# Start of the layer pipeline: where TensorE waits for the prepared weights before the first layer-0 group

A Trainium2 kernel in raw Bass, reviewed for correctness before it was run.

## The reference

~~~python
import numpy as np
import jax
import jax.numpy as jnp
def _softmax(x, axis=-1):
    return jax.nn.softmax(x, axis=axis)
def _gelu(x):
    return jax.nn.gelu(x, approximate=True)
def _silu(x):
    return jax.nn.silu(x)
def _sigmoid(x):
    return jax.nn.sigmoid(x)
def _layernorm(x, axis=-1, eps=1e-05):
    m = jnp.mean(x, axis=axis, keepdims=True)
    v = jnp.var(x, axis=axis, keepdims=True)
    return (x - m) / jnp.sqrt(v + eps)
def _scatter_add(tgt, idx, src, axis=0):
    return tgt.at[idx].add(src)
def _segment_sum(src, seg, n):
    return jax.ops.segment_sum(src, seg, n)
kernel_name = 'mk_adj_resnorm_d4_adj_r2_63b20f'
def setup_inputs(seed: int=0):
    np.random.seed(seed)
    _w = jnp.asarray
    def _rec_inputs():
        import jax
        import jax.numpy as jnp
        _gk = jax.random.key(seed)
        x = -0.0005207 + 1.001 * jax.random.normal(jax.random.fold_in(_gk, 1), (64, 128, 128), jnp.float32)
        _a = jax.random.bernoulli(jax.random.fold_in(_gk, 2), 0.125, (64, 128, 128))
        _a = jnp.logical_or(_a, jnp.swapaxes(_a, -1, -2))
        _a = jnp.logical_or(_a, jnp.eye(128, dtype=bool))
        _af = _a.astype(jnp.float32)
        _af = _af * jax.random.uniform(jax.random.fold_in(_gk, 3), (64, 128, 128), jnp.float32, 0.05, 1)
        adj = _af
        return (x, adj)
    x, adj = _rec_inputs()
    def _L0_gnn_setup():
        import jax, jax.numpy as jnp
        import numpy as np
        key = jax.random.key(seed)
        k1, k2, k3, k4 = jax.random.split(key, 4)
        B, N, D = (8, 1024, 128)
        embeddings = jax.random.normal(k1, (B, N, D), dtype=jnp.float32)
        adjacency_matrix = jax.random.uniform(k2, (B, N, N), dtype=jnp.float32)
        cost_matrix = jax.random.uniform(k3, (B, N, N), dtype=jnp.float32)
        W = jax.random.normal(k4, (D, 2 * D), dtype=jnp.float32) * (1.0 / np.sqrt(2 * D))
        b = jnp.zeros((D,), dtype=jnp.float32)
        return {'embeddings': embeddings, 'adjacency_matrix': adjacency_matrix, 'cost_matrix': cost_matrix, 'W': W, 'b': b}
    _L0_gnn_all = _L0_gnn_setup()
    _L0_gnn_in = {k: v for k, v in _L0_gnn_all.items() if k in ('W', 'b')}
    del _L0_gnn_all
    def _L1_gnn_setup():
        import jax, jax.numpy as jnp
        import numpy as np
        NEG_SLOPE = 0.2
        key = jax.random.key(seed)
        k1, k2, k3, k4 = jax.random.split(key, 4)
        B, n, d_in, d_out = (8, 1024, 128, 128)
        x = jax.random.normal(k1, (B, n, d_in), dtype=jnp.float32)
        adj = jax.random.uniform(k2, (B, n, n), dtype=jnp.float32)
        W = jax.random.normal(k3, (d_in, d_out), dtype=jnp.float32) * np.sqrt(2.0 / (d_in + d_out))
        a = jax.random.normal(k4, (2 * d_out,), dtype=jnp.float32) * np.sqrt(2.0 / (2 * d_out + 1))
        return {'x': x, 'adj': adj, 'W': W, 'a': a}
    _L1_gnn_all = _L1_gnn_setup()
    _L1_gnn_in = {k: v for k, v in _L1_gnn_all.items() if k in ('W', 'a')}
    del _L1_gnn_all
    def _L2_gnn_setup():
        import jax, jax.numpy as jnp
        import numpy as np
        key = jax.random.key(seed)
        k1, k2, k3 = jax.random.split(key, 3)
        B, N, Din, Dout = (8, 2048, 128, 128)
        x = jax.random.normal(k1, (B, N, Din), dtype=jnp.float32)
        adj = jax.random.uniform(k2, (B, N, N), dtype=jnp.float32)
        limit = float(np.sqrt(6.0 / (Din + Dout)))
        weight = jax.random.uniform(k3, (Din, Dout), dtype=jnp.float32, minval=-limit, maxval=limit)
        bias = jnp.zeros((Dout,), dtype=jnp.float32)
        return {'x': x, 'adj': adj, 'weight': weight, 'bias': bias}
    _L2_gnn_all = _L2_gnn_setup()
    _L2_gnn_in = {k: v for k, v in _L2_gnn_all.items() if k in ('weight', 'bias')}
    del _L2_gnn_all
    def _L3_gnn_setup():
        import jax, jax.numpy as jnp
        import numpy as np
        B, S, H, HID = (1, 512, 128, 128)
        LN_EPS = 1e-05
        def _layernorm(y, gamma, beta):
            mu = jnp.mean(y, axis=-1, keepdims=True)
            var = jnp.mean(jnp.square(y - mu), axis=-1, keepdims=True)
            return (y - mu) * jax.lax.rsqrt(var + LN_EPS) * gamma + beta
        key = jax.random.key(seed)
        ks = jax.random.split(key, 8)
        x = jax.random.normal(ks[0], (B, S, H), dtype=jnp.float32)
        adj = jax.random.uniform(ks[1], (B, S, S), dtype=jnp.float32)
        W1 = jax.random.normal(ks[2], (2 * H, HID), dtype=jnp.float32) / np.sqrt(2 * H)
        b1 = jnp.zeros((HID,), dtype=jnp.float32)
        W2 = jax.random.normal(ks[3], (HID, HID), dtype=jnp.float32) / np.sqrt(HID)
        b2 = jnp.zeros((HID,), dtype=jnp.float32)
        gamma = jnp.ones((HID,), dtype=jnp.float32)
        beta = jnp.zeros((HID,), dtype=jnp.float32)
        return {'x': x, 'adj': adj, 'W1': W1, 'b1': b1, 'W2': W2, 'b2': b2, 'gamma': gamma, 'beta': beta}
    _L3_gnn_all = _L3_gnn_setup()
    _L3_gnn_in = {k: v for k, v in _L3_gnn_all.items() if k in ('W1', 'b1', 'W2', 'b2', 'gamma', 'beta')}
    del _L3_gnn_all
    return {'x': x, 'adj': adj, 'L0_gnn_W': _L0_gnn_in['W'], 'L0_gnn_b': _L0_gnn_in['b'], 'L1_gnn_W': _L1_gnn_in['W'], 'L1_gnn_a': _L1_gnn_in['a'], 'L2_gnn_weight': _L2_gnn_in['weight'], 'L2_gnn_bias': _L2_gnn_in['bias'], 'L3_gnn_W1': _L3_gnn_in['W1'], 'L3_gnn_b1': _L3_gnn_in['b1'], 'L3_gnn_W2': _L3_gnn_in['W2'], 'L3_gnn_b2': _L3_gnn_in['b2'], 'L3_gnn_gamma': _L3_gnn_in['gamma'], 'L3_gnn_beta': _L3_gnn_in['beta']}
def reference(x, adj, L0_gnn_W, L0_gnn_b, L1_gnn_W, L1_gnn_a, L2_gnn_weight, L2_gnn_bias, L3_gnn_W1, L3_gnn_b1, L3_gnn_W2, L3_gnn_b2, L3_gnn_gamma, L3_gnn_beta):
    import jax
    import jax.numpy as jnp
    def _L0_gnn_ref(embeddings, adjacency_matrix, cost_matrix, W, b):
        import jax, jax.numpy as jnp
        import numpy as np
        degree = adjacency_matrix.sum(axis=-1)[:, :, None]
        sum_neighbors = jnp.einsum('bid,bij->bjd', embeddings, cost_matrix) / degree
        concatenated = jnp.concatenate([embeddings, sum_neighbors], axis=-1)
        out = jnp.einsum('bnk,dk->bnd', concatenated, W) + b
        return jax.nn.relu(out)
    def _L1_gnn_ref(x, adj, W, a):
        import jax, jax.numpy as jnp
        import numpy as np
        NEG_SLOPE = 0.2
        d_out = W.shape[1]
        h = jnp.einsum('bni,io->bno', x, W)
        x_weighted = jnp.einsum('bnm,bmo->bno', adj, h)
        a_src, a_dst = (a[:d_out], a[d_out:])
        s_i = h @ a_src
        s_j = h @ a_dst
        e = jax.nn.leaky_relu(s_i[:, :, None] + s_j[:, None, :], NEG_SLOPE)
        alpha = jax.nn.softmax(e, axis=2)
        out = jnp.einsum('bnm,bmo->bno', alpha, h) + x_weighted
        return jax.nn.leaky_relu(out, NEG_SLOPE)
    def _L2_gnn_ref(x, adj, weight, bias):
        import jax, jax.numpy as jnp
        import numpy as np
        B, N, _ = x.shape
        adj = adj + jnp.eye(N, dtype=adj.dtype)[None]
        degree = adj.sum(axis=2)
        d_inv_sqrt = degree ** (-0.5)
        d_inv_sqrt = jnp.where(jnp.isinf(d_inv_sqrt), 0.0, d_inv_sqrt)
        adj_norm = d_inv_sqrt[:, :, None] * adj * d_inv_sqrt[:, None, :]
        support = jnp.einsum('bnd,de->bne', x, weight)
        out = jnp.einsum('bnm,bme->bne', adj_norm, support) + bias
        return out
    def _L3_gnn_ref(x, adj, W1, b1, W2, b2, gamma, beta):
        import jax, jax.numpy as jnp
        import numpy as np
        B, S, H, HID = (1, 512, 128, 128)
        LN_EPS = 1e-05
        def _layernorm(y, gamma, beta):
            mu = jnp.mean(y, axis=-1, keepdims=True)
            var = jnp.mean(jnp.square(y - mu), axis=-1, keepdims=True)
            return (y - mu) * jax.lax.rsqrt(var + LN_EPS) * gamma + beta
        hi = jnp.einsum('bsh,hk->bsk', x, W1[:H])
        hj = jnp.einsum('bsh,hk->bsk', x, W1[H:])
        h = jax.nn.relu(hi[:, :, None, :] + hj[:, None, :, :] + b1)
        y = jnp.einsum('bijk,kl->bijl', h, W2) + b2
        y = _layernorm(y, gamma, beta)
        out = jnp.einsum('bij,bijh->bih', adj, y)
        return out
    x = _layernorm(x + _L0_gnn_ref(x, adj, adj, L0_gnn_W, L0_gnn_b), axis=-1)
    x = _layernorm(x + _L1_gnn_ref(x, adj, L1_gnn_W, L1_gnn_a), axis=-1)
    x = _layernorm(x + _L2_gnn_ref(x, adj, L2_gnn_weight, L2_gnn_bias), axis=-1)
    x = _layernorm(x + _L3_gnn_ref(x, adj, L3_gnn_W1, L3_gnn_b1, L3_gnn_W2, L3_gnn_b2, L3_gnn_gamma, L3_gnn_beta), axis=-1)
    return x
_drawn_inputs = setup_inputs
def setup_inputs(seed=0):
    import zlib
    import numpy as np
    out = dict(_drawn_inputs(seed))
    spreads = {'L0_gnn_b': (0.0, 0.1),
     'L2_gnn_bias': (0.0, 0.1),
     'L3_gnn_b1': (0.0, 0.1),
     'L3_gnn_b2': (0.0, 0.1),
     'L3_gnn_gamma': (1.0, 0.2),
     'L3_gnn_beta': (0.0, 0.1)}
    factors = {}
    for name, (base, spread) in spreads.items():
        noise = np.random.default_rng([zlib.crc32(name.encode()), seed]).standard_normal(out[name].shape)
        drawn = base * np.exp(spread * noise) if base else spread * noise
        out[name] = jnp.asarray(drawn.astype(out[name].dtype))
    for name, factor in factors.items():
        out[name] = (out[name] * factor).astype(out[name].dtype)
    return out
~~~

## The kernel before

This version passed the check below.

Parts that the change does not touch are left out, as marked.

~~~python
from contextlib import ExitStack
import concourse.bass as bass
from concourse import mybir
F32 = mybir.dt.float32
BF16 = mybir.dt.bfloat16
ALU = mybir.AluOpType
ACT = mybir.ActivationFunctionType
AX = mybir.AxisListType
EPS = 1e-5
SLOPE = 0.2
def graph_layers_kernel(nc, x, adj, w0, b0, w1, a1, w2, b2, e_w1, e_b1, e_w2, e_b2, e_gamma, e_beta, out):
    GRAPHS, N, D = x.shape
    P = 128
    assert N == P and D == P
    G = 4
    GROUPS = GRAPHS // G
    GW = G * P
    J = 16
    CHUNKS = P // J
    BANK = 4
    BANKS = J // BANK
    PIECE = 8
    PIECES = P // PIECE
    PER = J // PIECE
    WIDE = 8
    REDUCE_AT = 10
    INVERT_AT = 12
    WEIGH_AT = 14
    HR = 4
    AHEAD = 2
    with ExitStack() as ctx:
        def sb(name, shape, dt=F32):
            return ctx.enter_context(nc.sbuf_tensor(name, shape, dt))
        def sem(name):
            return ctx.enter_context(nc.semaphore(name))
# ... lines 36 to 50 left out
        e_b1_sb = sb("e_b1_sb", [P, 1])
        e_w2_sb = sb("e_w2_sb", [P, P])
        w2c = sb("w2c", [P, P])
        rowB = sb("rowB", [P, 2, P])
        rowH = sb("rowH", [P, 3, 2, P], BF16)
        bias16 = sb("bias16", [P, 2, BANK, P], BF16)
        gammaB = sb("gammaB", [P, P])
        betaB = sb("betaB", [P, P])
        mean_c = sb("mean_c", [P, 2])
        eps_c = sb("eps_c", [P, 1])
        half_c = sb("half_c", [P, G])
        hid = sb("hid", [P, HR, PIECE, P])
        xq = sb("xq", [P, G, P])
        adjq = sb("adjq", [P, G, P])
        xT = hid[:, 0, 0:G, :]
        proj = sb("proj", [P, G, P])
        y0 = sb("y0", [P, G, P])
        x1T = sb("x1T", [P, G, P])
        h1 = sb("h1", [P, G, P])
        att = sb("att", [P, G, P])
        attT = sb("attT", [P, G, P])
        y1 = sb("y1", [P, G, P])
        x2T = sb("x2T", [P, G, P])
        adjr = sb("adjr", [P, G, P])
        adjT = sb("adjT", [P, G, P])
        supp = sb("supp", [P, G, P])
        y2 = sb("y2", [P, G, P])
        x2b = sb("x2b", [P, G, P])
        x3T = sb("x3T", [P, G, P])
        deg = sb("deg", [P, GRAPHS])
        rdeg = sb("rdeg", [P, G])
        dis = sb("dis", [P, GRAPHS])
        dtmp = sb("dtmp", [P, 3, G])
        soft = sb("soft", [P, 4, G])
        lnst = [sb(f"lnst{k}", [P, G, 6]) for k in range(3)]
        lnmv = [sb(f"lnmv{k}", [P, G, 2]) for k in range(3)]
        lnve = [sb(f"lnve{k}", [P, G]) for k in range(3)]
        lnnm = [sb(f"lnnm{k}", [P, G]) for k in range(3)]
        lnrs = [sb(f"lnrs{k}", [P, 2, G]) for k in range(3)]
        sq = sb("sq", [P, 2, WIDE, P])
        junk = sb("junk", [P, J - WIDE, P])
        ss = sb("ss", [P, 2, J])
        sd = sb("sd", [P, 2, J])
        rs = sb("rs", [P, 2, J])
        wt = sb("wt", [P, 2, J])
        acc = sb("acc", [P, 4, P])
        fin = sb("fin", [P, 3, P])
        carrier = sb("carrier", [P, 2])
        fst = sb("fst", [P, 6])
        fmv = sb("fmv", [P, 2])
        fsd = sb("fsd", [P, 2])
        psum = ctx.enter_context(nc.psum_tensor("psum", [P, 8, 512], F32))
        bank = [psum[:, k, :] for k in range(8)]
        def z_of(c, m, n=1):
            at = (c % 2) * J + m
            return psum[:, :, :].rearrange("p k n -> p (k n)")[:, at * P:(at + n) * P]
        def graphs_of(k):
            return bank[k][:, :].rearrange("p (g n) -> p g n", g=G)
        def per_graph(t):
            return t[:, :].unsqueeze(2).to_broadcast([P, G, P])
        s_w = sem("weights_loaded")
        s_cst = sem("constants_set")
        s_wT = sem("w0_transposed")
        s_set = sem("setup_step")
        s_wready = sem("weights_ready")
        s_xq = sem("x_group_loaded")
        s_aq = sem("adj_group_loaded")
        s_r = sem("adj_again_loaded")
        s_all = sem("kept_inputs_loaded")
        s_xt = sem("xT_in_psum")
        s_xte = sem("xT_ready")
        s_xp = sem("self_and_neighbour_products")
        s_pe = sem("proj_ready")
        s_ag = sem("aggregated_in_psum")
        s_d0 = sem("vector_L0_step")
        s_rs = [sem(f"rsqrt_ready{k}") for k in range(3)]
        s_ve = [sem(f"variance_ready{k}") for k in range(3)]
        s_pw = [sem(f"power_ready{k}") for k in range(3)]
        s_ds = sem("degree_shifted")
        s_dp = sem("degree_power")
        s_dis = sem("dis_ready")
        s_x1 = sem("x1_ready")
        s_x1k = sem("x1_kept")
        s_x1t = sem("x1T_in_psum")
        s_x1e = sem("x1T_ready")
        s_h = sem("h_in_psum")
        s_e = sem("scores_in_psum")
        s_he = sem("h_ready")
        s_sc = sem("scores_copied")
        s_lk = sem("leaky_scores_ready")
        s_d1 = sem("vector_L1_step")
        s_ex = sem("exp_ready")
        s_att = sem("attention_ready")
        s_at = sem("attention_T_in_psum")
        s_ate = sem("attention_T_ready")
        s_mh = sem("attended_in_psum")
        s_rl = sem("attended_relu_ready")
        s_xr = sem("x1_plus_relu_ready")
        s_x2 = sem("x2_ready")
        s_x2k = sem("x2_kept")
        s_x2t = sem("x2T_in_psum")
        s_x2e = sem("x2T_ready")
        s_tr = sem("adjT_in_psum")
        s_tre = sem("adjT_ready")
        s_su = sem("support_in_psum")
        s_sue = sem("support_ready")
        s_xb = sem("x2_plus_bias_ready")
        s_cv = sem("convolved_in_psum")
        s_d2 = sem("vector_L2_step")
        s_x3 = sem("x3_ready")
        s_x3t = sem("x3T_in_psum")
        s_x3e = sem("x3T_ready")
        s_ab = sem("a_and_b_in_psum")
        s_abe = sem("a_and_b_ready")
        s_x3b = sem("residual_ready")
        s_pre = sem("sums_ready")
        s_hid = sem("hidden_ready")
        s_z = sem("z_bank_ready")
        s_sq = sem("squares_ready")
        s_half = sem("squares_halved")
        s_red = sem("squares_summed")
        s_ac = sem("accumulated_squares")
        s_sd = sem("deviation_ready")
        s_inv = sem("deviation_inverted")
        s_wk = sem("weights_of_chunk_ready")
        s_acc = sem("z_accumulated")
        s_fin = sem("finish_step")
        s_gam = sem("scaled_and_residual_added")
        s_fsd = sem("finish_deviation")
        s_res = sem("result_ready")
        s_out = sem("result_stored")
        def cols(t, q):
            return t[:, bass.ds(q * G, G), :]
        def free(engine, s, count):
            if not isinstance(count, int) or count > 0:
                engine.wait_ge(s, count)
        def upto(count):
            return min(count, GROUPS) if isinstance(count, int) else count
        LAGS = 5
        def run_layers(engine, steps):
            for t in range(LAGS + 1):
                steps(t, [0 <= t - lag < GROUPS for lag in range(LAGS + 1)])
            with engine.Fori(LAGS + 1, GROUPS) as t:
                steps(t, [True] * (LAGS + 1))
            for t in range(GROUPS, GROUPS + LAGS - 1):
                steps(t, [0 <= t - lag < GROUPS for lag in range(LAGS + 1)])
        LAST = GROUPS - 1
        block = ctx.enter_context(nc.Block())
        @block.sync
        def _(sp):
            def row(ap):
                return ap.rearrange("(a n) -> a n", a=1).to_broadcast([P, ap.shape[0]])
            for dst, s in ((w0_sb[:, :], w0), (w1_sb[:, :], w1), (w2_sb[:, :], w2),
                           (e_w1_sb[:, :, :], e_w1.rearrange("(t h) k -> h t k", t=2)),
                           (e_w2_sb[:, :], e_w2), (e_b1_sb[:, :], e_b1.rearrange("(k a) -> k a", a=1)),
                           (a1B[:, :], row(a1)), (b2B[:, :], row(b2)), (gammaB[:, :], row(e_gamma)),
                           (betaB[:, :], row(e_beta)), (rowB[:, 0, :], row(b0)), (rowB[:, 1, :], row(e_b2))):
                sp.dma_start(dst, s).then_inc(s_w, 16)
            def group(t, q):
                return t[bass.ds(q * G, G), :, :].rearrange("g n d -> n g d")
            def kept(q):
                sp.wait_ge(s_all, q * 32)
                sp.dma_start(cols(x_all, q), group(x, q)).then_inc(s_all, 16)
                sp.dma_start(cols(adj_all, q), group(adj, q)).then_inc(s_all, 16)
            def for_l0(q):
                sp.wait_ge(s_xq, q * 16)
                sp.wait_ge(s_xt, q)
                sp.dma_start(xq[:, :, :], group(x, q)).then_inc(s_xq, 16)
                sp.wait_ge(s_aq, q * 16)
                sp.wait_ge(s_ag, q)
                sp.dma_start(adjq[:, :, :], group(adj, q)).then_inc(s_aq, 16)
            def for_l2(q):
                sp.wait_ge(s_r, q * 16)
                sp.wait_ge(s_tr, q)
                sp.dma_start(adjr[:, :, :], group(adj, q)).then_inc(s_r, 16)
            for q in range(4):
                for_l0(q)
                kept(q)
            for_l2(0)
            with sp.Fori(4, GROUPS) as q:
                kept(q)
                for_l0(q)
                for_l2(q - 3)
            for q in range(GROUPS - 3, GROUPS):
                for_l2(q)
            with sp.Fori(0, GRAPHS) as b:
                sp.wait_ge(s_res, b + 1)
                sp.dma_start(out[bass.ds(b, 1), :, :].rearrange("g n d -> n g d"),
                             x_all[:, bass.ds(b, 1), :]).then_inc(s_out, 16)
            sp.wait_ge(s_out, 16 * GRAPHS)
        @block.tensor
        def _(pe):
            def transposes(k, source):
                for g in range(G):
                    last = nc.tensor.transpose(bank[k][:, g * P:(g + 1) * P], source[:, g, :], ident[:, :])
                return last
            pe.wait_ge(s_w, 16 * 12)
            pe.wait_ge(s_cst, 1)
            nc.tensor.transpose(bank[0][:, 0:P], w0_sb[:, 0:P], ident[:, :])
            nc.tensor.transpose(bank[0][:, P:2 * P], w0_sb[:, P:2 * P], ident[:, :]).then_inc(s_wT, 1)
            pe.wait_ge(s_wready, 1)
            def l0_transpose(q):
                pe.wait_ge(s_xq, (q + 1) * 16)
                free(pe, s_x1e, q - 1)
                transposes(0, xq).then_inc(s_xt, 1)
            def l0_project(q):
                pe.wait_ge(s_xte, q + 1)
                free(pe, s_d0, 3 * q - 1)
                nc.tensor.matmul(bank[1][:, :], ones16[:, :], bias16[:, 0, :, :], start=True, stop=False,
                                 skip_group_check=True)
                for g in range(G):
                    nc.tensor.matmul(bank[1][:, g * P:(g + 1) * P], xT[:, g, :], w0T[:, 0, :],
                                     start=False, stop=(g == G - 1), skip_group_check=True)
                for g in range(G):
                    last = nc.tensor.matmul(bank[2][:, g * P:(g + 1) * P], xT[:, g, :], w0T[:, 1, :],
                                            start=True, stop=True)
                last.then_inc(s_xp, 1)
            def l0_aggregate(q):
                pe.wait_ge(s_aq, (q + 1) * 16)
                pe.wait_ge(s_pe, q + 1)
                for g in range(G):
                    last = nc.tensor.matmul(bank[2][:, g * P:(g + 1) * P], adjq[:, g, :], proj[:, g, :],
                                            start=True, stop=True)
                last.then_inc(s_ag, 1)
            def l0_x1T(q):
                pe.wait_ge(s_x1, q + 1)
                pe.wait_ge(s_xte, upto(q + 2))
                transposes(0, y0).then_inc(s_x1t, 1)
            def l1_h(q):
                pe.wait_ge(s_x1e, q + 1)
                free(pe, s_x2e, q - 1)
                for g in range(G):
                    last = nc.tensor.matmul(bank[5][:, g * P:(g + 1) * P], x1T[:, g, :], w1_sb[:, :],
                                            start=True, stop=True)
                last.then_inc(s_h, 1)
            def l1_scores(q):
                pe.wait_ge(s_x1e, q + 1)
                pe.wait_ge(s_ate, q)
                nc.tensor.matmul(bank[4][:, :], uB[:, 1, :], x1T[:, :, :], start=True, stop=False,
                                 skip_group_check=True)
                for g in range(G):
                    last = nc.tensor.matmul(bank[4][:, g * P:(g + 1) * P], x1T[:, g, :], uB[:, 0, :],
                                            start=False, stop=(g == G - 1), skip_group_check=True)
                last.then_inc(s_e, 1)
            def l1_transpose(q):
                pe.wait_ge(s_att, q + 1)
                transposes(4, att).then_inc(s_at, 1)
            def l1_attend(q):
                pe.wait_ge(s_ate, q + 1)
                pe.wait_ge(s_he, q + 1)
                free(pe, s_d1, q)
                for g in range(G):
                    last = nc.tensor.matmul(bank[3][:, g * P:(g + 1) * P], attT[:, g, :], h1[:, g, :],
                                            start=True, stop=True)
                last.then_inc(s_mh, 1)
            def l1_x2T(q):
                pe.wait_ge(s_x2, q + 1)
                pe.wait_ge(s_he, upto(q + 2))
                transposes(5, y1).then_inc(s_x2t, 1)
            def l2_adjT(q):
                pe.wait_ge(s_r, (q + 1) * 16)
                free(pe, s_d2, q)
                transposes(6, adjr).then_inc(s_tr, 1)
            def l2_support(q):
                pe.wait_ge(s_x2e, q + 1)
                free(pe, s_abe, q - 1)
                for g in range(G):
                    last = nc.tensor.matmul(bank[7][:, g * P:(g + 1) * P], x2T[:, g, :], w2_sb[:, :],
                                            start=True, stop=True)
                last.then_inc(s_su, 1)
            def l2_convolve(q):
                pe.wait_ge(s_tre, q + 1)
                pe.wait_ge(s_sue, q + 1)
                free(pe, s_abe, q)
                nc.tensor.matmul(bank[6][:, :], ident[:, :], supp[:, :, :], start=True, stop=False,
                                 skip_group_check=True)
                for g in range(G):
                    last = nc.tensor.matmul(bank[6][:, g * P:(g + 1) * P], adjT[:, g, :], supp[:, g, :],
                                            start=False, stop=(g == G - 1), skip_group_check=True)
                last.then_inc(s_cv, 1)
            def l2_x3T(q):
                pe.wait_ge(s_x3, q + 1)
                pe.wait_ge(s_tre, upto(q + 2))
                transposes(6, y2).then_inc(s_x3t, 1)
            def l3_inputs(q):
                pe.wait_ge(s_x3e, q + 1)
                pe.wait_ge(s_sue, upto(q + 2))
                nc.tensor.matmul(bank[6][:, :], e_w1_sb[:, 0, :], x3T[:, :, :], start=True, stop=True)
                nc.tensor.matmul(bank[7][:, :], e_w1_sb[:, 1, :], x3T[:, :, :], start=True, stop=True)\
                    .then_inc(s_ab, 1)
            def layers(t, on):
                if on[3]: l1_transpose(t - 3)
                if on[4]: l2_support(t - 4)
                if on[3]: l1_attend(t - 3)
                if on[4]: l2_adjT(t - 4)
                if on[2]: l1_scores(t - 2)
                if on[5]: l2_x3T(t - 5)
                if on[2]: l1_h(t - 2)
                if on[0]: l0_transpose(t)
                if on[5]: l3_inputs(t - 5)
                if on[0]: l0_project(t)
                if on[4]: l2_convolve(t - 4)
                if on[0]: l0_aggregate(t)
                if on[3]: l1_x2T(t - 3)
                if on[1]: l0_x1T(t - 1)
            run_layers(pe, layers)
            def edge_chunks(b, chunks, first):
                for c in chunks:
                    for k in range(BANKS):
                        piece = c * PER + k * BANK // PIECE
                        if k * BANK % PIECE == 0:
                            pe.wait_ge(s_hid, b * PIECES + piece + 1)
                        if not (first and c < 2):
                            pe.wait_ge(s_acc, b * P + (c - 2) * J + (k + 1) * BANK)
                        nc.tensor.matmul(z_of(c, k * BANK, BANK), ones16[:, :], bias16[:, 1, :, :],
                                         start=True, stop=False, skip_group_check=True)
                        for m in range(BANK):
                            last = nc.tensor.matmul(z_of(c, k * BANK + m),
                                                    hid[:, piece % HR, (k * BANK + m) % PIECE, :], w2c[:, :],
                                                    start=False, stop=(m == BANK - 1), skip_group_check=True)
                        last.then_inc(s_z, 1)
            pe.wait_ge(s_x1e, GROUPS)
            pe.wait_ge(s_d0, 3 * GROUPS)
            pe.wait_ge(s_d1, GROUPS)
            edge_chunks(0, range(1), True)
            l2_x3T(LAST)
            l3_inputs(LAST)
            pe.wait_ge(s_abe, GROUPS)
            edge_chunks(0, range(1, CHUNKS), True)
            with pe.Fori(1, GRAPHS) as b:
                edge_chunks(b, range(CHUNKS), False)
        @block.scalar
        def _(act):
            def copy_bank(dst, k):
                return nc.scalar.activation(dst, graphs_of(k), ACT.Copy)
            act.wait_ge(s_wT, 1)
            nc.scalar.activation(w0T[:, :, :], bank[0][:, 0:2 * P].rearrange("p (t n) -> p t n", t=2), ACT.Copy)\
                .then_inc(s_set, 1)
            def normalise(k, y, q, done):
                act.wait_ge(s_rs[k], q + 1)
                for g in range(G):
                    last = nc.scalar.activation(y[:, g, :], y[:, g, :], ACT.Identity, bias=lnrs[k][:, 1, g:g + 1],
                                                scale=lnrs[k][:, 0, g:g + 1])
                last.then_inc(done, 1)
            def keep(y, q, ready, done):
                act.wait_ge(ready, q + 1)
                nc.scalar.activation(cols(x_all, q), y[:, :, :], ACT.Copy).then_inc(done, 1)
            def l0_xT(q):
                act.wait_ge(s_xt, q + 1)
                act.wait_ge(s_xp, q)
                copy_bank(xT[:, :, :], 0).then_inc(s_xte, 1)
            def l0_proj(q):
                act.wait_ge(s_xp, q + 1)
                act.wait_ge(s_ag, q)
                copy_bank(proj[:, :, :], 2).then_inc(s_pe, 1)
            def l0_x1T(q):
                act.wait_ge(s_x1t, q + 1)
                act.wait_ge(s_e, q)
                act.wait_ge(s_h, q)
                copy_bank(x1T[:, :, :], 0).then_inc(s_x1e, 1)
            def l1_h(q):
                act.wait_ge(s_h, q + 1)
                act.wait_ge(s_mh, q)
                copy_bank(h1[:, :, :], 5).then_inc(s_he, 1)
            def l1_scores(q):
                act.wait_ge(s_e, q + 1)
                act.wait_ge(s_at, q)
                copy_bank(att[:, :, :], 4).then_inc(s_sc, 1)
            def l1_exp(q):
                act.wait_ge(s_lk, q + 1)
                for g in range(G):
                    last = nc.scalar.activation(att[:, g, :], att[:, g, :], ACT.Exp, bias=soft[:, 1, g:g + 1],
                                                accum_out=soft[:, 2, g:g + 1])
                last.then_inc(s_ex, 1)
            def l1_attT(q):
                act.wait_ge(s_at, q + 1)
                act.wait_ge(s_mh, q)
                copy_bank(attT[:, :, :], 4).then_inc(s_ate, 1)
            def l1_relu(q):
                act.wait_ge(s_mh, q + 1)
                act.wait_ge(s_x2t, q)
                act.wait_ge(s_x2k, q)
                nc.scalar.activation(y1[:, :, :], graphs_of(3), ACT.Relu, scale=1.0 - SLOPE).then_inc(s_rl, 1)
            def l1_x2T(q):
                act.wait_ge(s_x2t, q + 1)
                act.wait_ge(s_su, q)
                copy_bank(x2T[:, :, :], 5).then_inc(s_x2e, 1)
            def l2_adjT(q):
                act.wait_ge(s_tr, q + 1)
                act.wait_ge(s_cv, q)
                copy_bank(adjT[:, :, :], 6).then_inc(s_tre, 1)
            def l2_support(q):
                act.wait_ge(s_su, q + 1)
                act.wait_ge(s_dis, q + 1)
                act.wait_ge(s_cv, q)
                for g in range(G):
                    last = nc.scalar.activation(supp[:, g, :], bank[7][:, g * P:(g + 1) * P], ACT.Copy,
                                                scale=dis[:, bass.ds(q * G + g, 1)])
                last.then_inc(s_sue, 1)
            def l2_x3T(q):
                act.wait_ge(s_x3t, q + 1)
                act.wait_ge(s_ab, q)
                copy_bank(x3T[:, :, :], 6).then_inc(s_x3e, 1)
            def l3_inputs(q):
                act.wait_ge(s_ab, q + 1)
                nc.scalar.activation(cols(aT_all, q), graphs_of(6), ACT.Identity, bias=e_b1_sb[:, 0:1])
                copy_bank(cols(bT_all, q), 7).then_inc(s_abe, 1)
# ... lines 458 to 480 left out
            SPLIT = 8
# ... lines 482 to 530 left out
        def _(pool):
# ... lines 532 to 552 left out
            def l2_bias(q):
                pool.wait_ge(s_x2k, q + 1)
                pool.wait_ge(s_d2, q)
                nc.gpsimd.tensor_tensor(x2b[:, :, :], cols(x_all, q),
                                        b2B[:, :].unsqueeze(1).to_broadcast([P, G, P]), ALU.add).then_inc(s_xb, 1)
            pool.wait_ge(s_wready, 1)
            def layers(t, on):
                if on[5]: rsqrt(2, t - 5)
# ... lines 561 to 586 left out
            SCALE_AT = 6
# ... lines 588 to 609 left out
        def _(dve):
# ... lines 611 to 638 left out
            step(nc.vector.tensor_copy(mean_c[:, :], u[:, :]))
            nc.vector.tensor_copy(mean_c[:, :], u[:, :]).then_inc(s_wready, 1)
            def norm_stats(k, y, q):
                for g in range(G):
# ... lines 643 to 761 left out
            FINISH = {0: 0, 3: 1, 4: 2, 6: 3, 7: 4}
            FINISH_AFTER = 3
# ... lines 764 to 813 left out
_INS = ['x', 'adj', 'L0_gnn_W', 'L0_gnn_b', 'L1_gnn_W', 'L1_gnn_a', 'L2_gnn_weight', 'L2_gnn_bias', 'L3_gnn_W1',
        'L3_gnn_b1', 'L3_gnn_W2', 'L3_gnn_b2', 'L3_gnn_gamma', 'L3_gnn_beta']
_OUTS = [((64, 128, 128), 'float32')]
def kernel(**inputs):
# ... lines 818 to 823 left out
    for name in _INS:
        a = _np.ascontiguousarray(inputs[name])
        arrays[f"in_{name}_dram"] = a
        args.append(nc.dram_tensor(f"in_{name}_dram", a.shape, _mybir.dt.from_np(a.dtype), kind="ExternalInput").ap())
    for i, (shape, dtype) in enumerate(_OUTS):
        dt = _mybir.dt.from_np(_np.dtype(dtype))
        args.append(nc.dram_tensor(f"out_{i}_dram", shape, dt, kind="ExternalOutput").ap())
# ... lines 831 to 834 left out
~~~

## The change

The TensorE program used to wait for `s_wready`, the signal that all derived weights are prepared, before it started any layer work. The change moves that wait into `l0_project`, the first step that multiplies by `w0T` and `bias16`. The transposes of the first x group need only `xq` and `ident`. They can therefore run while VectorE and ScalarE are still preparing weights, which shortens the start-up.

~~~diff
--- before.py
+++ after.py
@@ -247,14 +247,14 @@
             pe.wait_ge(s_w, 16 * 12)
             pe.wait_ge(s_cst, 1)
             nc.tensor.transpose(bank[0][:, 0:P], w0_sb[:, 0:P], ident[:, :])
             nc.tensor.transpose(bank[0][:, P:2 * P], w0_sb[:, P:2 * P], ident[:, :]).then_inc(s_wT, 1)
-            pe.wait_ge(s_wready, 1)
             def l0_transpose(q):
                 pe.wait_ge(s_xq, (q + 1) * 16)
                 free(pe, s_x1e, q - 1)
                 transposes(0, xq).then_inc(s_xt, 1)
             def l0_project(q):
+                pe.wait_ge(s_wready, 1)
                 pe.wait_ge(s_xte, q + 1)
                 free(pe, s_d0, 3 * q - 1)
                 nc.tensor.matmul(bank[1][:, :], ones16[:, :], bias16[:, 0, :, :], start=True, stop=False,
                                  skip_group_check=True)
~~~

## The check

The check is the build for the chip, then a run in the instruction-level simulator with its race detector on. The run must end, and the outputs must be finite and agree with the reference within bounds. The ways it can end:

A. it passes
B. a data race: two accesses to the same memory (SBUF, PSUM or DRAM) that nothing orders, a PSUM bank conflict among them
C. a semaphore race: a wait that different increments can meet, or an increment or clear that is not ordered with a wait and can change what the wait sees
D. deadlock or hang: instructions wait on each other for ever, whether the build finds the cycle, the simulator stops, or the run times out
E. NaN or inf turns up in an output or on the way
F. wrong values: finite, but they differ from the reference by more than the check allows
G. a read of memory that was never written or still holds another tile's data, or an access out of bounds
H. the build refuses the kernel: no space, an operand or instruction that the hardware rules do not allow, or a check of the builder such as low-precision accumulation
I. the chip stops the program with an error

## The review, before the run

**What the removed wait ordered.** At its old place `pe.wait_ge(s_wready, 1)` stood between the two w0 transposes and every later PE instruction. `s_wready` comes from VectorE's last setup instruction, `nc.vector.tensor_copy(mean_c[:, :], u[:, :]).then_inc(s_wready, 1)`. ScalarE's copy of w0T raises `s_set`, the setup chain's semaphore. The middle of that chain is left out, but since the earlier version passed, `s_wready` presumably followed that copy. The wait then protected both the operands of the projection and the PSUM bank used for the w0 transposes.

**PSUM bank 0, first trip (least trust).**
- PE writes `bank[0][:, 0:P]` and `bank[0][:, P:2 * P]` with w0 blocks; the second transpose raises `s_wT`.
- ScalarE does `act.wait_ge(s_wT, 1)` and reads `bank[0][:, 0:2 * P]` into `w0T`.
- PE now goes straight to `layers(0, ...)`, where only `on[0]` is true, so `l0_transpose(0)` is its next work.
- Its waits are `pe.wait_ge(s_xq, 16)` and `free(pe, s_x1e, -1)`; `free` emits nothing for a count of -1.
- `transposes(0, xq)` then writes all 512 columns of bank 0, among them the 256 that ScalarE is reading.

The search for another ordering edge finds none. `s_xq` reaches 16 from the DMA of x group 0, which waits only for `s_xq >= 0` and `s_xt >= 0`. SP never waits on ScalarE or on setup. The `s_xte` and relocated `s_wready` waits in `l0_project` come after the overwrite. ScalarE's own program order puts its w0T copy before its xT copy, but that does not hold PE back.

The overlap is also likely in time. PE waits for all 12 weight DMAs (`s_w >= 192`), and the x load is queued directly behind them. ScalarE needs semaphore latency plus a 256-column activation, perhaps after a table load. PE may start the x transposes as soon as x lands. The Trainium skill's PSUM page says a TensorE write and a ScalarE read in the same bank and quadrant at once are a collision; here even the addresses overlap. If the run went on, `w0T` could hold transposed x, which would spoil layer 0 for every graph.

**Later trips of bank 0.** `l0_transpose(1)` follows `l0_project(0)`, which waited for `s_xte >= 1`, so ScalarE has read xT of group 0. ScalarE executes in order, so its w0T copy is finished too. `l0_x1T` and the wait on `s_x1e` cover the other users. Only q = 0 is exposed.

**Projection operands.** `w0T`, `ones16` and `bias16` are still read after `pe.wait_ge(s_wready, 1)`. `uB`, `w2c` and other derived weights are used later in PE program order, so they remain covered.

**Identity.** The x transposes read `ident`, already covered by `pe.wait_ge(s_cst, 1)`. `xq` is covered by its DMA wait.

**Scratch in hid.** `xT` aliases `hid[:, 0, 0:G, :]`, and ScalarE could now fill it earlier. Whether setup uses `hid` as scratch cannot be seen in the shown lines; this is secondary.

**Counts and deadlock.** `s_wready` is raised once and never cleared in the shown code. Waiting for `>= 1` on each trip passes at once after the first. Setup needs `s_wT`, raised before the new wait, so there is no cycle. No count or increment changes.

**Shapes, dtypes, space, numerics.** No operand or allocation changes. The build has nothing new to refuse, and there is no new unwritten read.

The race detector should report PE's write of bank 0 against ScalarE's read before output comparison matters.

Chances: A 5%, B 88%, C 1%, D 1%, E 1%, F 3%, G 0.5%, H 0.2%, I 0.3%.

Forecast: B.

## The result

The version failed with a data race.

~~~text
PsumBankConflict: PSUM bank conflict (core 0): PE WRITE(psum) and the earlier Activation READ(psum) both use PSUM bank 0, partitions 0-31, and nothing orders them: the earlier instruction is Activation instruction #1 and engine PE is only synchronized with Activation instructions through #0. Two engines may not access one 2048-byte PSUM bank within the same 32-partition quadrant at the same time, reads included and whether or not their bytes overlap (here partitions 0-127 on Activation and 0-127 on PE): the bank is one single-ported RAM per partition and the hardware does not arbitrate. On trn2 the NEFF runs to completion and NRT reports TRAINIUM_NC_ERROR_TYPE_PSUM_COLLISION (NRT_EXEC_COMPLETED_WITH_ERR, code 1004), a colliding read can return corrupted data and a colliding Activation or DVE write is mostly dropped; measured for every pairing of a PE write, an Activation read or write and a DVE read or write in one block, clean across quadrants and across banks. Order the two with a semaphore wait, or put them on different banks. (neuron-cc's scheduler fences such pairs, in a pass concourse does not run; Tile serializes the accesses to each PSUM bank.)
Prior Instruction I-1361 : ACT Activation wait:S[w0_transposed]>=1 out=[dt.float32@w0T_set:[[256, 128], [1, 256]]] in=[dt.float32@psum_set:[[4096, 128], [1, 256]], 0, 1, 0] func=ActivationFunctionType.Copy  update:S[setup_step]++1
Current Instruction I-188 :  PE Matmult wait:S[x_group_loaded]>=16 out=[dt.float32@psum_set:[[4096, 128], [1, 128]]] in=[dt.float32@ident_set:[[128, 128], [1, 128]], dt.float32@xq_set:[[512, 128], [1, 128]]] start_tensor_calc=True stop_tensor_calc=True is_transpose=True tile_size=(128, 128) tile_position=(0, 0) 
~~~

## The repair

A later version passed the same check. Against the failing version:

~~~diff
--- before.py
+++ after.py
@@ -240,20 +240,20 @@
             sp.wait_ge(s_out, 16 * GRAPHS)
         @block.tensor
         def _(pe):
             def transposes(k, source):
                 for g in range(G):
                     last = nc.tensor.transpose(bank[k][:, g * P:(g + 1) * P], source[:, g, :], ident[:, :])
                 return last
             pe.wait_ge(s_w, 16 * 12)
             pe.wait_ge(s_cst, 1)
-            nc.tensor.transpose(bank[0][:, 0:P], w0_sb[:, 0:P], ident[:, :])
-            nc.tensor.transpose(bank[0][:, P:2 * P], w0_sb[:, P:2 * P], ident[:, :]).then_inc(s_wT, 1)
+            nc.tensor.transpose(bank[7][:, 0:P], w0_sb[:, 0:P], ident[:, :])
+            nc.tensor.transpose(bank[7][:, P:2 * P], w0_sb[:, P:2 * P], ident[:, :]).then_inc(s_wT, 1)
             def l0_transpose(q):
                 pe.wait_ge(s_xq, (q + 1) * 16)
                 free(pe, s_x1e, q - 1)
                 transposes(0, xq).then_inc(s_xt, 1)
             def l0_project(q):
                 pe.wait_ge(s_wready, 1)
                 pe.wait_ge(s_xte, q + 1)
                 free(pe, s_d0, 3 * q - 1)
                 nc.tensor.matmul(bank[1][:, :], ones16[:, :], bias16[:, 0, :, :], start=True, stop=False,
@@ -378,19 +378,19 @@
             pe.wait_ge(s_abe, GROUPS)
             edge_chunks(0, range(1, CHUNKS), True)
             with pe.Fori(1, GRAPHS) as b:
                 edge_chunks(b, range(CHUNKS), False)
         @block.scalar
         def _(act):
             def copy_bank(dst, k):
                 return nc.scalar.activation(dst, graphs_of(k), ACT.Copy)
             act.wait_ge(s_wT, 1)
-            nc.scalar.activation(w0T[:, :, :], bank[0][:, 0:2 * P].rearrange("p (t n) -> p t n", t=2), ACT.Copy)\
+            nc.scalar.activation(w0T[:, :, :], bank[7][:, 0:2 * P].rearrange("p (t n) -> p t n", t=2), ACT.Copy)\
                 .then_inc(s_set, 1)
             def normalise(k, y, q, done):
                 act.wait_ge(s_rs[k], q + 1)
                 for g in range(G):
                     last = nc.scalar.activation(y[:, g, :], y[:, g, :], ACT.Identity, bias=lnrs[k][:, 1, g:g + 1],
                                                 scale=lnrs[k][:, 0, g:g + 1])
                 last.then_inc(done, 1)
             def keep(y, q, ready, done):
                 act.wait_ge(ready, q + 1)
~~~

## Which parts matter

Each of these was run through the same check:

- only the part of the repair at lines 249 to 250 (from `nc.tensor.transpose(bank[0][:, 0:P], w0_sb[:, 0:P], ident[:, :])`) of the failing version: read memory that it had not written, or went out of bounds ("RuntimeError: Attempt to read data for psum tensor psum (id: 1) accessed memory that's uninitialized")
- only the part of the repair at lines 387 to 387 (from `nc.scalar.activation(w0T[:, :, :], bank[0][:, 0:2 * P].rearrange("p (t`) of the failing version: read memory that it had not written, or went out of bounds ("RuntimeError: Attempt to read data for psum tensor psum (id: 1) accessed memory that's uninitialized")

## Why

**The fault.** In its old place `pe.wait_ge(s_wready, 1)` had a second job beyond guarding operands. It kept TensorE off PSUM bank 0 until ScalarE had copied the transposed w0 out of it.

After the change, TensorE's order at the start is:

1. It waits for `pe.wait_ge(s_w, 16 * 12)` and `pe.wait_ge(s_cst, 1)`.
2. It writes `bank[0][:, 0:P]` and `bank[0][:, P:2 * P]` from `w0_sb`. The second transpose raises `s_wT`.
3. It enters `layers` at t = 0. Only `on[0]` is true, so the first work is `l0_transpose(0)`.
4. It waits for `s_xq` at (0 + 1) * 16 = 16. `free(pe, s_x1e, q - 1)` has a count of -1 and emits nothing.
5. `transposes(0, xq)` writes bank 0 again.

On ScalarE, `act.wait_ge(s_wT, 1)` starts the copy of `bank[0][:, 0:2 * P]` into `w0T`. Steps 3 to 5 wait on nothing that ScalarE raises. SP issues the x load for group 0 with counts of zero, since both `sp.wait_ge(s_xq, q * 16)` and `sp.wait_ge(s_xt, q)` have q = 0. The load therefore carries no order from ScalarE either.

**How the message matches.** The prior instruction waits for `w0_transposed` at 1, reads 256 PSUM columns on 128 partitions and writes `w0T`. The current one is a PE transpose of `xq` by `ident` with `wait:S[x_group_loaded]>=16`, which is q = 0. The tool says PE is synchronized with Activation only through instruction #0, while the read is #1. The bytes overlap as well: the transpose writes 128 columns from the bank's start, inside the 256 that ScalarE reads. The bank rule alone would have been enough for the report.

The relocated wait comes too late for this. At t = 0, `l0_project(0)` follows `l0_transpose(0)`.

**The repair.** It moves the w0 transposes and the ScalarE copy from bank 0 to bank 7 and leaves the wait in `l0_project`. The x transposes of group 0 then use a bank that ScalarE is not reading.

Bank 7 is next written by TensorE in `l2_support(0)`, at t = 4. By then TensorE has passed `pe.wait_ge(s_wready, 1)` and `pe.wait_ge(s_xte, q + 1)` with q = 0. The second count comes from ScalarE's xT copy, which follows its w0T copy on the same engine. So the copy out of bank 7 is ordered before the bank is used again. This removes the conflict and does not merely quiet the check.

Both places in the repair are needed, because they are the two ends of one hand-over. With only the TensorE lines moved, ScalarE would read bank 0, where w0 was never put and no write is ordered before the read. With only the ScalarE line moved, it would read bank 7 before anything wrote it. Both partial runs stopped on an uninitialized read of `psum`.

Putting the wait back in its old place also removes the conflict: that is the version before the change, which passed. It gives up the early x transposes.

**What is not settled.** The setup chain that leads from `s_set` to `s_wready` lies in lines that are left out. That it runs through ScalarE's copy follows from the earlier version passing, not from a printed line. No run shows what values `w0T` would have held.

## On a chip

Yes, it could do harm. The tool message and the Trainium skill's page "PSUM — Partial Sum Buffer" both say that the hardware does not arbitrate a TensorE write against a ScalarE read in one bank and quadrant: the run ends with status 1004 and the read can return wrong data. By the code, transposes that land before the copy would also put transposed x into `w0T`; whether the two overlap in time on a chip was not run.

## The review in hindsight

The review was right in letter, cause and place. The deciding step was to ask what the removed wait had ordered besides its operands, and to follow bank 0: "PE now goes straight to `layers(0, ...)`, where only `on[0]` is true, so `l0_transpose(0)` is its next work." It then closed both possible orderings with numbers, `free` at -1 and `s_xq` at 16, and named the exact pair that the tool reported.

Its remark that xT might be filled in `hid` too early remained open. The repaired version keeps the relocated wait and passed, so that reordering brought no failure.

The timing estimate in the paragraph that begins "The overlap is also likely in time" rests on no run and was not needed; the bank rule cited there is the one the tool applied. The report turns on the missing order between the two accesses.

## What to carry to other kernels

When a semaphore wait is moved later, list every buffer and PSUM bank touched between its old and new places, not only the operands that the semaphore is named for. A wait for "weights ready" may also be the only thing that frees a scratch bank for its next writer. Check the first trip separately, since guards with counts of zero or below give no order there. If a different bank is chosen instead, move writer and reader together and find the wait that holds that bank's next use behind the reader.
